# A change to a kernel

A Trainium2 kernel in Tile. Each change is traced through the code before it is run; then its result is given, and at the end why.

## The inputs

From the reference program:

~~~python
kernel_name = 'mk_xattn_ffn_d2_seqx_r8_7acc7f'
~~~

The reference program's inputs, by name, type and shape:

~~~text
x: float32 [8, 256, 128]
ctx_1024: float32 [8, 256, 128]
mask_Bx16xS2_ik1: int32 [8, 16, 256]
L0_xattn_Wq: float32 [128, 128]
L0_xattn_bq: float32 [128]
L0_xattn_Wk: float32 [128, 128]
L0_xattn_bk: float32 [128]
L0_xattn_Wv: float32 [128, 128]
L0_xattn_bv: float32 [128]
L0_ffn_W_router: float32 [128, 8]
L0_ffn_b_router: float32 [8]
L0_ffn_W1: float32 [8, 128, 512]
L0_ffn_b1: float32 [8, 512]
L0_ffn_W2: float32 [8, 512, 128]
L0_ffn_b2: float32 [8, 128]
L1_xattn_w_q: float32 [1024, 128]
L1_xattn_w_k: float32 [1024, 128]
L1_xattn_w_v: float32 [1024, 128]
L1_xattn_w_o: float32 [128, 1024]
L1_ffn_W_gate: float32 [128, 8]
L1_ffn_Wg: float32 [8, 128, 352]
L1_ffn_Wu: float32 [8, 128, 352]
L1_ffn_Wd: float32 [8, 352, 128]
~~~

## The kernel

This version passes the check below.

~~~python
import math
from contextlib import ExitStack
import concourse.bass as bass
import concourse.tile as tile
from concourse import mybir
from concourse.bass import ts
from concourse.masks import make_identity
from concourse._compat import with_exitstack
F32 = mybir.dt.float32
I32 = mybir.dt.int32
BF16 = mybir.dt.bfloat16
AF = mybir.ActivationFunctionType
ALU = mybir.AluOpType
AX = mybir.AxisListType
P = 128
B = 8
S = 256
QT = S // P
D = 128
H = 16
DK0 = 8
DK1 = 64
E = 8
FF0 = 512
FF1 = 352
G = 512
GT = G // P
NG = B * S // G
T = B * S
NT = T // P
NJ = (2 * T + E * (P - 1)) // P
ROW = D + 2
XT = T + P
NX = E * XT + E * P
NEG = -1.0e9
HUGE = 1.0e30
HH = H // 2
NS = QT * HH
LAG = 15
NC = H * DK1 // P
NU = NC // 2
NPART = 3
R_MASK = NPART * NPART * DK0
R_MAX = R_MASK + 2
R_ALL = R_MAX + NPART
VP = 32
EPS = 1e-5
CH0 = [(c * P, P) for c in range(FF0 // P)]
CH1 = [(c, min(P, FF1 - c)) for c in range(0, FF1, P)]
@with_exitstack
def kernel_body(
    ctx: ExitStack,
    tc: tile.TileContext,
    x: bass.AP,
    ctxT: bass.AP,
    hash_k: bass.AP,
    hash_q: bass.AP,
    wq0: bass.AP,
    wk0: bass.AP,
    bq0: bass.AP,
    bk0: bass.AP,
    wv0: bass.AP,
    bv0: bass.AP,
    wr0: bass.AP,
    br0: bass.AP,
    w1: bass.AP,
    b1: bass.AP,
    w2: bass.AP,
    b2: bass.AP,
    wq1: bass.AP,
    wk1: bass.AP,
    wv1: bass.AP,
    wo1: bass.AP,
    wr1: bass.AP,
    wg: bass.AP,
    wu: bass.AP,
    wd: bass.AP,
    out: bass.AP,
):
    nc = tc.nc
    cst = ctx.enter_context(tc.tile_pool(name="cst", bufs=1))
    kv = ctx.enter_context(tc.tile_pool(name="kv", bufs=2))
    wk = ctx.enter_context(tc.tile_pool(name="wk", bufs=2))
    sm = ctx.enter_context(tc.tile_pool(name="sm", bufs=2))
    dp = ctx.enter_context(tc.tile_pool(name="dp", bufs=3, space=bass.MemoryType.DRAM))
    dr = ctx.enter_context(tc.tile_pool(name="dr", bufs=1, space=bass.MemoryType.DRAM))
    ps = ctx.enter_context(tc.tile_pool(name="ps", bufs=2, space=bass.MemoryType.PSUM))
    ET = mybir.EngineType
    ctx.enter_context(tc.manual_schedule(engines={ET.PE, ET.Activation, ET.DVE, ET.SP}))
    def bank(tag, name, dt=F32):
        return ps.tile([P, 512 * 4 // mybir.dt.size(dt)], dt, tag=tag, name=name, bufs=1 if tag in ("pv", "y") else 2)
    writes = {}
    def after(dma, key):
        for w in writes.get(key, ()):
            tc.add_manual_dep(
                dma.ins, w.ins.name,
                mybir.DependencyInfo(mybir.DependencyClass.Sync, mybir.DependencyReason.DATA),
                reason="rows by index",
            )
        return dma
    def free(key, dma):
        tc.declare_no_dep(dma.ins, group=key, reason="disjoint rows")
        tc.add_to_no_dep_group(key, dma.ins)
        writes.setdefault(key, []).append(dma)
    side = []
    def tick():
        for g in list(side):
            if next(g, side) is side:
                side.remove(g)
    def drain():
        while side:
            tick()
    def load(shape, src, name, dt=F32, pool=cst, tag=None, bufs=None, eng=nc.sync):
        t = pool.tile(shape, dt, tag=tag or name, name=name, bufs=bufs)
        eng.dma_start(out=t, in_=src)
        return t
    xb = [cst.tile([P, QT, D], F32, tag=f"x{b}", name=f"x{b}") for b in range(B)]
    xt = [xb[i // QT][:, i % QT, :] for i in range(NT)]
    ct = [cst.tile([P, S], F32, tag=f"c{b}", name=f"c{b}") for b in range(B)]
    def load_x(b):
        nc.sync.dma_start(out=xb[b], in_=x[ts(b, S), :].rearrange("(t p) d -> p t d", p=P))
    def load_c(b):
        nc.sync.dma_start(out=ct[b], in_=ctxT[:, ts(b, S)])
    brow = wk.tile([1, 2, D], F32, tag="xnT4", name="brow", bufs=1)
    with nc.allow_non_contiguous_dma(reason="two rows of biases, once"):
        for i, src in enumerate((bq0, bk0)):
            nc.scalar.dma_start(
                out=brow[:, i, :].rearrange("o (d g j) -> o d g j", d=DK0, g=4),
                in_=src.rearrange("(o j z) g -> o z g j", o=1, z=32)[:, :DK0],
            )
    load_x(0)
    wq0_pad = load([P, 4, P], wq0, "wq0p", pool=wk, tag="g2", bufs=5)
    load_c(0)
    wk0_pad = load([P, 4, P], wk0, "wk0p", pool=wk, tag="g2", bufs=5)
    mask_sb = load([P, S], hash_k.rearrange("b (h s) -> (b h) s", s=S), "mask", dt=I32, pool=wk, tag="ns", bufs=4)
    load_x(1)
    load_c(1)
    wv0_sb = load([P, D], wv0, "wv0")
    bv0_sb = load([P, D], bv0.to_broadcast([P, D]), "bv0")
    load_x(2)
    load_c(2)
    wr0_sb = cst.tile([P, E], F32, tag="wr0", name="wr0")
    br0_sb = cst.tile([P, E], F32, tag="br0", name="br0")
    b2_sb = cst.tile([E, D], F32, tag="b2", name="b2")
    wr1_sb = cst.tile([P, E], F32, tag="wr1", name="wr1")
    w2_sb = cst.tile([P, E, len(CH0), D], F32, tag="w2", name="w2")
    wq1_sb = cst.tile([P, H * DK1], F32, tag="wq1", name="wq1")
    wk1_sb = cst.tile([P, H * DK1], F32, tag="wk1", name="wk1")
    wv1_sb = cst.tile([P, H * DK1], F32, tag="wv1", name="wv1")
    wo1_sb = cst.tile([P, NC, D], F32, tag="wo1", name="wo1")
    wa0 = dr.tile([E, D, FF0 + len(CH0)], F32, tag="wa0", name="wa0")
    wa1 = dr.tile([E, D, 2 * FF1], F32, tag="wa1", name="wa1")
    def put(out, in_):
        return lambda: nc.sync.dma_start(out=out, in_=in_)
    w1s = [put(wa0[e, :, :FF0], w1[e]) for e in range(E)]
    w2s = [put(w2_sb[:, e], w2[e].rearrange("(c p) d -> p c d", p=P)) for e in range(E)]
    w1s += [
        put(t[:, ts(c, 512)], src[:, ts(c, 512)])
        for c in range(2) for t, src in ((wk1_sb, wk1), (wv1_sb, wv1), (wq1_sb, wq1))
    ]
    w1s.append(put(wo1_sb, wo1.rearrange("(c p) d -> p c d", p=P)))
    later = [put(wr0_sb, wr0), put(br0_sb, br0.to_broadcast([P, E])), put(b2_sb, b2), put(wr1_sb, wr1)]
    for b in range(3, B):
        later += [lambda b=b: load_x(b), lambda b=b: load_c(b)] + w1s[:3] + w2s[:1]
        del w1s[:3], w2s[:1]
    later += w2s + w1s
    def load_packed():
        for e in range(E):
            for i, src in enumerate((wg, wu)):
                nc.sync.dma_start(out=wa1[e, :, i * FF1 : (i + 1) * FF1], in_=src[e])
                yield
    def load_later():
        for f in later:
            f()
            yield
            yield
        with nc.allow_non_contiguous_dma(reason="rows of four biases, once"):
            nc.sync.dma_start(out=wa0[:, :, FF0:], in_=b1.rearrange("p (e c) -> e p c", e=E))
        yield
        b2q = cst.tile([E, NPART, D], BF16, tag="b2q", name="b2q")
        b2r = wk.tile([E, D], F32, tag="xT", name="b2r", bufs=3)
        nc.vector.tensor_copy(b2q[:, 0, :], b2_sb)
        nc.vector.tensor_tensor(b2r, b2_sb, b2q[:, 0, :], ALU.subtract)
        nc.vector.tensor_copy(b2q[:, 1, :], b2r)
        nc.vector.tensor_tensor(b2q[:, 2, :], b2r, b2q[:, 1, :], ALU.subtract)
        yield
        for i in range(NPART):
            nc.sync.dma_start(out=b2p[i : i + 1, :], in_=b2q[:, i, :])
        for i in range(2):
            yield
            t = wk.tile([P, E, ROW], I32, tag="rows", name=f"blank{i}")
            nc.gpsimd.memset(t, 0)
            nc.gpsimd.iota(t[:, :, D : D + 1], pattern=[[P, E]], base=2 * T + i * E * P, channel_multiplier=1)
            yield
            yield
            for to in ((xs[0][E * XT :, :], xs[1][E * XT :, :]), (blank,))[i]:
                nc.sync.dma_start(out=to.rearrange("(k p) w -> p k w", p=P), in_=t.bitcast(F32))
    ident = cst.tile([P, P], F32, tag="ident", name="ident")
    make_identity(nc, ident)
    one = cst.tile([1, 1], F32, tag="one", name="one")
    nc.gpsimd.memset(one, 1.0)
    mhalf = cst.tile([P, GT], F32, tag="mhalf", name="mhalf")
    nc.gpsimd.memset(mhalf, -0.5)
    minus1 = cst.tile([P, GT], F32, tag="minus1", name="minus1")
    nc.gpsimd.memset(minus1, -1.0)
    ident_b = cst.tile([P, P], BF16, tag="identb", name="identb")
    nc.vector.tensor_copy(ident_b, ident)
    wq0_sb = cst.tile([P, D], F32, tag="wq0", name="wq0")
    wk0_sb = cst.tile([P, D], F32, tag="wk0", name="wk0")
    b2p = cst.tile([NPART, E * D], BF16, tag="b2p", name="b2p")
    xs = [dr.tile([NX, ROW], F32, tag=f"xs{l}", name=f"xs{l}") for l in range(2)]
    ys = [dr.tile([2 * T + 2 * E * P, D], F32, tag=f"ys{l}", name=f"ys{l}") for l in range(2)]
    blank = dr.tile([E * P, ROW], F32, tag="blank", name="blank")
    q9s, k9s, v0s = [], [], []
    for i in range(3):
        q9s.append(kv.tile([P, H, S], BF16, tag="q9", name=f"q9_{i}", bufs=3))
        k9s.append(kv.tile([P, H, S], BF16, tag="k9", name=f"k9_{i}", bufs=3))
    for i in range(4):
        v0s.append(kv.tile([P, QT, H, VP], F32, tag="v1", name=f"v0_{i}", bufs=4))
    ones = cst.tile([P, P], BF16, tag="ones", name="ones")
    upper = cst.tile([P, P], BF16, tag="upper", name="upper")
    dest = cst.tile([P, NT, 2], I32, tag="dest", name="dest")
    tile_no = cst.tile([P, 1], F32, tag="tno", name="tno")
    full = cst.tile([P, E, NT], F32, tag="full", name="full")
    upto = cst.tile([P, E, E], F32, tag="upto", name="upto")
    tri = cst.tile([P, S], F32, tag="tri", name="tri")
    rev = cst.tile([P, GT, E], F32, tag="rev", name="rev")
    taken = [cst.tile([P, NT + 1, E], F32, tag=f"tk{l}", name=f"tk{l}") for l in range(2)]
    minus = cst.tile([H, S], BF16, tag="minus", name="minus")
    nc.gpsimd.memset(minus, -1.0)
    def for_maxima(i):
        for r in range(R_MAX, R_ALL):
            nc.sync.dma_start(out=k9s[i][r : r + 1, :, :], in_=minus)
    def buffers(i):
        nc.gpsimd.memset(v0s[i], 0.0)
        nc.gpsimd.memset(v0s[i][:, :, :, DK0 : DK0 + 1], 1.0)
    def constants():
        nc.gpsimd.memset(v0s[3], 0.0)
        nc.gpsimd.memset(v0s[3][:, :, :, DK0 : DK0 + 1], 1.0)
        nc.gpsimd.memset(ones, 1.0)
        nc.gpsimd.affine_select(
            out=upper, in_=ones, pattern=[[1, P]], compare_op=ALU.is_gt, fill=0.0,
            base=0, channel_multiplier=-1,
        )
        nc.gpsimd.iota(dest, pattern=[[2 * P, NT], [P, 2]], base=0, channel_multiplier=1)
        nc.gpsimd.iota(tile_no, pattern=[[0, 1]], base=0, channel_multiplier=1, allow_small_or_imprecise_dtypes=True)
        nc.gpsimd.iota(
            full, pattern=[[XT, E], [P, NT]], base=0, channel_multiplier=0, allow_small_or_imprecise_dtypes=True
        )
        yield
        nc.gpsimd.memset(upto, 1.0)
        nc.gpsimd.affine_select(
            out=upto, in_=upto, pattern=[[1, E], [-1, E]], compare_op=ALU.is_ge, fill=0.0,
            base=0, channel_multiplier=0,
        )
        nc.gpsimd.memset(tri, 0.0)
        nc.gpsimd.affine_select(
            out=tri[:, P:], in_=tri[:, P:], pattern=[[-1, P]], compare_op=ALU.is_ge,
            fill=-HUGE, base=0, channel_multiplier=1,
        )
        for e in range(E):
            nc.gpsimd.memset(rev[:, :, e : e + 1], float(E - e))
        for l in range(2):
            nc.gpsimd.tensor_copy(taken[l][:, 0, :], full[:, :, 0])
        yield
    def norm_T(tiles, name, rows=None):
        n = len(tiles)
        mv = sm.tile([P, GT, 2], F32, tag="mv", name=f"mv{name}", bufs=3)
        for i, t in enumerate(tiles):
            st = sm.tile([P, 6], F32, tag="bn", name=f"st{name}_{i}", bufs=3)
            nc.vector.bn_stats(out=st, in_=t)
            nc.vector.bn_aggr(out=mv[:, i, :], in_=st)
            if i == 1 and n > 2:
                yield
        ve = sm.tile([P, GT], F32, tag="ve", name=f"ve{name}", bufs=3)
        nc.vector.tensor_scalar(ve[:, :n], mv[:, :n, 1], EPS, None, ALU.add)
        rs = sm.tile([P, GT], F32, tag="rs", name=f"rs{name}", bufs=3)
        nc.gpsimd.tensor_tensor(rs[:, :n], ve[:, :n], mhalf[:, :n], ALU.pow)
        yield
        yield
        xns = []
        for i, t in enumerate(tiles):
            if rows is None:
                xn = sm.tile([P, D], F32, tag="xn", name=f"xn{name}_{i}", bufs=4)
                to = xn
            else:
                xn = rows[:, i, 0, :D]
                to, t = rows[:, i, :, :D], t.unsqueeze(1).to_broadcast([P, 2, D])
            nc.vector.tensor_scalar(to, t, mv[:, i, 0:1], rs[:, i : i + 1], ALU.subtract, ALU.mult)
            xns.append(xn)
            if i == 1 and n > 2:
                yield
        yield
        pt = bank("pt", f"np{name}")
        for i, xn in enumerate(xns):
            nc.tensor.transpose(pt[:, ts(i, P)], xn, ident)
        xnT = wk.tile([P, n * P], F32, tag=f"xnT{n}", name=f"xnT{name}", bufs=2 if n == QT else 1)
        nc.scalar.copy(xnT, pt[:, : n * P])
        yield
        return xnT
    c0 = [{} for _ in range(B)]
    def prep0(b):
        q9, k9, v = q9s[b % 3], k9s[b % 3], v0s[b % 4]
        xnT = yield from norm_T(xt[b * QT : (b + 1) * QT], f"a{b}")
        pq = bank("pt", f"pq0_{b}")
        nc.tensor.matmul(pq[:, :S], lhsT=wq0_sb, rhs=xnT, start=True, stop=True)
        nc.tensor.matmul(pq[:, S:], lhsT=wk0_sb, rhs=ct[b], start=True, stop=True)
        f = wk.tile([P, 2, S], F32, tag="g2", name=f"qk{b}", bufs=5)
        nc.scalar.activation(f[:, 0, :], pq[:, :S], AF.Identity, bias=bqk[:, 0:1], scale=1.0 / math.sqrt(DK0))
        nc.scalar.activation(f[:, 1, :], pq[:, S:], AF.Identity, bias=bqk[:, 1:2])
        yield
        part = wk.tile([P, NPART, 2, S], BF16, tag="pT", name=f"part{b}")
        rest = wk.tile([P, 2, S], F32, tag="g2", name=f"rest{b}", bufs=5)
        eng = nc.vector if b < 2 else nc.gpsimd
        eng.tensor_copy(part[:, 0], f)
        eng.tensor_tensor(rest, f, part[:, 0], ALU.subtract)
        eng.tensor_copy(part[:, 1], rest)
        eng.tensor_tensor(part[:, 2], rest, part[:, 1], ALU.subtract)
        yield
        pv = bank("pt", f"pvp0_{b}")
        for t in range(QT):
            nc.tensor.matmul(pv[:, ts(t, D)], lhsT=ct[b][:, ts(t, P)], rhs=wv0_sb, start=True, stop=True)
        nc.vector.tensor_tensor(
            v[:, :, :, :DK0],
            pv[:, : QT * D].rearrange("p (t h d) -> p t h d", t=QT, d=DK0),
            bv0_sb.rearrange("p (h d) -> p h d", d=DK0).unsqueeze(1).to_broadcast([P, QT, H, DK0]),
            ALU.add,
        )
        yield
        for _ in range(6 if b >= 2 else 0):
            yield
        for t, k in ((q9, 0), (k9, 2)):
            for i in range(2):
                nc.sync.dma_start(
                    out=t[R_MASK + i : R_MASK + i + 1, :, :], in_=mrow[b * H : (b + 1) * H, k + i, :]
                )
            yield
        rows = dp.tile([2, R_MASK, H, S], BF16, tag="rows", name=f"rows{b}")
        for n, by in ((0, "(i j d) h s -> j (d h) i s"), (1, "(i j d) h s -> i (d h) j s")):
            to = rows[n].rearrange(by, i=NPART, j=NPART)
            eng = nc.scalar if b == 0 and n == 1 else nc.sync
            for i in range(NPART):
                eng.dma_start(out=to[i], in_=part[:, :, n, :])
                if b > 1 and i:
                    yield
        nc.sync.dma_start(out=q9[:R_MASK, :, :], in_=rows[0])
        nc.sync.dma_start(out=k9[:R_MASK, :, :], in_=rows[1])
        yield
    def scores(b, i):
        if i == 0:
            c0[b]["mx"] = sm.tile([P, QT, H], F32, tag="mx", name=f"mx{b}", bufs=3)
        u, qt = divmod(i, QT)
        sc = bank("sc", f"sc{b}_{i}").rearrange("p (h s) -> p h s", s=S)
        for k in range(2):
            h = 2 * u + k
            nc.tensor.matmul(
                sc[:, k, :], lhsT=q9s[b % 3][:R_MAX, h, ts(qt, P)], rhs=k9s[b % 3][:R_MAX, h, :],
                start=True, stop=True,
            )
        nc.vector.tensor_reduce(c0[b]["mx"][:, qt, 2 * u : 2 * u + 2], sc, AX.X, ALU.max)
    def maxima(b, hf):
        mx = c0[b]["mx"][:, :, ts(hf, HH)]
        m3 = sm.tile([P, QT, NPART, HH], BF16, tag="m3", name=f"m3_{b}_{hf}")
        rest = sm.tile([P, QT, HH], F32, tag="mrest", name=f"mrest{b}_{hf}")
        nc.vector.tensor_copy(m3[:, :, 0, :], mx)
        nc.vector.tensor_tensor(rest, mx, m3[:, :, 0, :], ALU.subtract)
        nc.vector.tensor_copy(m3[:, :, 1, :], rest)
        nc.vector.tensor_tensor(m3[:, :, 2, :], rest, m3[:, :, 1, :], ALU.subtract)
        yield
        pm = bank("pt", f"pm{b}_{hf}", BF16)
        for qt in range(QT):
            nc.tensor.transpose(
                pm[: NPART * HH, ts(qt, P)], m3[:, qt].rearrange("p r h -> p (r h)"), ident_b
            )
        mT = sm.tile([NPART * HH, S], BF16, tag="mT", name=f"mT{b}_{hf}")
        nc.scalar.copy(mT, pm[: NPART * HH, :S])
        yield
        for r in range(NPART):
            nc.sync.dma_start(
                out=q9s[b % 3][R_MAX + r : R_MAX + r + 1, ts(hf, HH), :], in_=mT[ts(r, HH), :]
            )
        yield
    def probs(b, h):
        st = bank("st", f"st{b}_{h}")
        for t in range(QT):
            nc.tensor.matmul(
                st[:, ts(t, S)], lhsT=k9s[b % 3][:R_ALL, h, ts(t, P)], rhs=q9s[b % 3][:R_ALL, h, :],
                start=True, stop=True,
            )
        if h % 4 == 0:
            c0[b][h // 4] = wk.tile([P, 4, QT, S], F32, tag="pr", name=f"pT0_{b}_{h}", bufs=3)
        pT = c0[b][h // 4][:, h % 4]
        nc.scalar.activation(pT.rearrange("p t s -> p (t s)"), st, AF.Exp)
    def values0(b, g):
        if g % 2 == 0:
            c0[b]["o"] = bank(("pv", "y")[g // 2], f"o0_{b}_{g}").rearrange("p (g s) -> p g s", s=S)
        for t in range(QT):
            for j in range(4):
                h = 4 * g + j
                nc.tensor.matmul(
                    c0[b]["o"][32 * j : 32 * j + VP, g % 2, :], lhsT=v0s[b % 4][:, t, h, :],
                    rhs=c0[b][g][:, j, t, :], start=(t == 0), stop=(t == QT - 1),
                )
    def finish0(b, hf):
        o = c0[b]["o"].rearrange("p g s -> p (g s)")
        oT = wk.tile([P, 2, S], F32, tag="g2", name=f"oT0_{b}_{hf}", bufs=5)
        nc.scalar.copy(oT.rearrange("p g s -> p (g s)"), o)
        yield
        pt = bank("pt", f"po0_{b}_{hf}")
        for t in range(QT):
            for i in range(2):
                nc.tensor.transpose(pt[:, ts(2 * t + i, P)], oT[:, i, ts(t, P)], ident)
        o = pt.rearrange("p (a z) -> p a z", z=VP)
        rd = sm.tile([P, H], F32, tag="rd", name=f"rd{b}_{hf}")
        nc.vector.reciprocal(rd, o[:, :, DK0])
        on = sm.tile([P, H, DK0], F32, tag="on", name=f"on{b}_{hf}")
        nc.vector.tensor_tensor(on, o[:, :, :DK0], rd.unsqueeze(2).to_broadcast([P, H, DK0]), ALU.mult)
        yield
        w = HH * DK0
        xi = xb[b][:, :, ts(hf, w)]
        nc.vector.tensor_tensor(xi, xi, on.rearrange("p (t h) d -> p t (h d)", t=QT), ALU.add)
    def route(l, t0, GT, eng=nc.vector):
        name = f"{l}_{t0}"
        wr, br = ((wr0_sb, br0_sb), (wr1_sb, None))[l]
        tiles = slice(t0, t0 + GT)
        rows = wk.tile([P, G // P, 2, ROW], F32, tag="rows", name=f"rows{name}")[:, :GT]
        nc.gpsimd.tensor_copy(rows[:, :, :, D].bitcast(I32), dest[:, tiles, :])
        xnT = yield from norm_T(xt[tiles], f"r{name}", rows)
        pl = bank("pt", f"pl{name}")
        for i in range(GT):
            nc.tensor.matmul(pl[:, ts(i, E)], lhsT=xnT[:, ts(i, P)], rhs=wr, start=True, stop=True)
        def s8(tag):
            return sm.tile([P, GT, E], F32, tag=tag + str(GT), name=f"{tag}{name}", bufs=1)
        def s1(tag):
            return sm.tile([P, GT], F32, tag=tag + str(GT), name=f"{tag}{name}", bufs=1)
        def over(t):
            return t.unsqueeze(2).to_broadcast([P, GT, E])
        lg = s8("lg")
        logits = pl[:, : GT * E].rearrange("p (t e) -> p t e", e=E)
        if br is None:
            nc.vector.tensor_copy(lg, logits)
        else:
            nc.vector.tensor_tensor(lg, logits, br.unsqueeze(1).to_broadcast([P, GT, E]), ALU.add)
        oh = sm.tile([P, 2, GT, E], F32, tag=f"oh{GT}", name=f"oh{name}", bufs=1)
        def first_max(src, k):
            m, cand, c = s1(f"m{k}"), s8(f"ca{k}"), s1(f"c{k}")
            nc.vector.tensor_reduce(m, src, AX.X, ALU.max)
            nc.vector.tensor_tensor(cand, src, over(m), ALU.is_equal)
            nc.vector.tensor_tensor(cand, cand, rev[:, :GT], ALU.mult)
            nc.vector.tensor_reduce(c, cand, AX.X, ALU.max)
            nc.vector.tensor_tensor(oh[:, k], rev[:, :GT], over(c), ALU.is_equal)
            return m
        m1 = first_max(lg, 0)
        yield
        rest = s8("rest")
        nc.vector.scalar_tensor_tensor(rest, oh[:, 0], -HUGE, lg, ALU.mult, ALU.add)
        m2 = first_max(rest, 1)
        both = sm.tile([P, GT, E], BF16, tag=f"both{GT}", name=f"both{name}")
        eng.tensor_tensor(both, oh[:, 0], oh[:, 1], ALU.add)
        d, ex = s1("d"), s1("ex")
        eng.tensor_tensor(d, m2, m1, ALU.subtract)
        nc.scalar.activation(ex, d, AF.Exp)
        yield
        pr = bank("pt", f"pr{name}")[:, : 2 * GT * E].rearrange("p (a t e) -> p a t e", a=2, e=E)
        for a, m in enumerate((upper, ones)):
            nc.tensor.matmul(
                pr[:, a].rearrange("p t e -> p (t e)"), lhsT=m, rhs=both.rearrange("p t e -> p (t e)"),
                start=True, stop=True,
            )
        if eng is nc.gpsimd:
            seen = sm.tile([P, 2, GT, E], F32, tag=f"seen{GT}", name=f"seen{name}", bufs=1)
            nc.scalar.copy(seen, pr)
            pr = seen
        for i in range(GT):
            k = t0 + i
            eng.tensor_tensor(taken[l][:, k + 1, :], taken[l][:, k, :], pr[:, 1, i, :], ALU.add)
        rank = s8("rank")
        eng.tensor_tensor(rank, pr[:, 0], taken[l][:, tiles, :], ALU.add)
        slot = sm.tile([P, 2, GT, E], F32, tag=f"slot{GT}", name=f"slot{name}", bufs=1)
        eng.tensor_tensor(slot, oh, rank.unsqueeze(1).to_broadcast([P, 2, GT, E]), ALU.mult)
        at = sm.tile([P, 2, GT], F32, tag=f"at{GT}", name=f"at{name}", bufs=1)
        if eng is nc.vector:
            eng.tensor_reduce(at, slot, AX.X, ALU.add)
        else:
            for n in (4, 2, 1):
                to = at.unsqueeze(3) if n == 1 else slot[:, :, :, :n]
                eng.tensor_tensor(to, slot[:, :, :, :n], slot[:, :, :, n : 2 * n], ALU.add)
        ati = sm.tile([P, 2, GT], I32, tag=f"ati{GT}", name=f"ati{name}", bufs=2)
        eng.tensor_copy(ati, at)
        eng.tensor_scalar(d, ex, 1.0, None, ALU.add)
        if eng is nc.vector:
            eng.reciprocal(rows[:, :, 0, D + 1], d)
        else:
            eng.tensor_tensor(rows[:, :, 0, D + 1], d, minus1[:, :GT], ALU.pow)
        eng.tensor_tensor(rows[:, :, 1, D + 1], ex, rows[:, :, 0, D + 1], ALU.mult)
        for i in range(GT):
            for k in range(2):
                to = bass.IndirectOffsetOnAxis(ap=ati[:, k, i : i + 1], axis=0)
                free(
                    f"xs{l}",
                    nc.gpsimd.indirect_dma_start(
                        out=xs[l][:, :], out_offset=to, in_=rows[:, i, k, :], in_offset=None
                    ),
                )
    def table(l):
        n = taken[l][:, NT, :]
        last = sm.tile([P, E], I32, tag="last", name=f"last{l}")
        nc.vector.tensor_copy(last, n)
        has = sm.tile([P, E, NT], F32, tag="has", name=f"has{l}", bufs=1)
        nc.vector.tensor_tensor(has, n.unsqueeze(2).to_broadcast([P, E, NT]), full, ALU.is_gt)
        nt = sm.tile([P, E], F32, tag="nt", name=f"nt{l}")
        nc.vector.tensor_reduce(nt, has, AX.X, ALU.add)
        cum = sm.tile([P, E, E], F32, tag="cum", name=f"cum{l}", bufs=1)
        nc.vector.tensor_tensor(cum, nt.unsqueeze(1).to_broadcast([P, E, E]), upto, ALU.mult)
        end = sm.tile([P, E], F32, tag="end", name=f"end{l}")
        nc.vector.tensor_reduce(end, cum, AX.X, ALU.add)
        past = sm.tile([P, 2, E], F32, tag="past", name=f"past{l}")
        nc.vector.tensor_scalar(past[:, 0, :], end, tile_no, None, ALU.is_le)
        nc.vector.tensor_tensor(past[:, 1, :], past[:, 0, :], nt, ALU.mult)
        ek = sm.tile([P, 2], F32, tag="ek", name=f"ek{l}")
        nc.vector.tensor_reduce(ek, past, AX.X, ALU.add)
        k = sm.tile([P, 2], F32, tag="k", name=f"k{l}")
        nc.vector.tensor_scalar(k[:, 0:1], ek[:, 1:2], tile_no, -float(P), ALU.subtract, ALU.mult)
        tab = sm.tile([P, 2], I32, tag="tab", name=f"tab{l}")
        nc.vector.scalar_tensor_tensor(tab[:, 1:2], ek[:, 0:1], float(XT), k[:, 0:1], ALU.mult, ALU.add)
        nc.vector.tensor_scalar(tab[:, 0:1], ek[:, 0:1], float(E - 1), None, ALU.min)
        for i in range(E):
            eng = (nc.sync, nc.scalar)[i % 2]
            row = eng.value_load(last[0:1, i : i + 1], min_val=0, max_val=NX - P)
            free(f"xs{l}", eng.dma_start(out=xs[l][bass.ds(row, P), :], in_=blank[ts(i, P), :]))
        return tab
    def experts(l, tab):
        ch = (CH0, CH1)[l]
        w2nd = second[l].rearrange("p e c d -> p (e c d)")
        regs, tiles = {}, {}
        def look_up(j):
            def get(i, eng, hi):
                return nc.values_load(
                    tab[j : j + 1, i : i + 1], engines=(eng,), min_val=0, max_val=hi,
                    skip_runtime_bounds_check_because="table() keeps it in range for any counts",
                )
            e, row, pe = get(0, ET.SP, E - 1), get(1, ET.SP, NX - P), get(0, ET.PE, E - 1)
            regs[j] = (e, row, pe)
        def fetch(j):
            e, row, _ = regs[j]
            xj = wk.tile([P, ROW], F32, tag="xj", name=f"xj{l}_{j}", bufs=10)
            after(nc.sync.dma_start(out=xj, in_=xs[l][bass.ds(row, P), :]), f"xs{l}")
            src = (wa0, wa1)[l]
            if j % 2 == 0:
                tiles["w"] = wk.tile([P, 2, 2 * FF1], F32, tag="pr", name=f"wj{l}_{j}", bufs=3)
            wj = tiles["w"][:, j % 2, : src.shape[2]]
            nc.sync.dma_start(out=wj, in_=src[bass.ds(e, 1), :, :].rearrange("o p w -> p (o w)"))
            tiles[j] = {"x": xj, "w": wj}
        def flip(j):
            pt = bank("pt", f"px{l}_{j}")[:, :P]
            nc.tensor.transpose(pt, tiles[j]["x"][:, :D], ident)
            xT = wk.tile([P, P], F32, tag="xT", name=f"xT{l}_{j}", bufs=3)
            (nc.vector.tensor_copy if l == 0 else nc.scalar.copy)(xT, pt)
            tiles[j]["xT"] = xT
        def hidden(j):
            xT, wj = tiles[j]["xT"], tiles[j]["w"]
            if l == 0:
                hs, phs = [], []
                for z in range(2):
                    hs.append(wk.tile([P, 2, P], F32, tag="g2", name=f"h{l}_{j}_{z}", bufs=5))
                    phs.append(bank(("sc", "st")[z], f"ph{l}_{j}_{z}"))
                    for i in range(2):
                        o = (2 * z + i) * P
                        nc.tensor.matmul(phs[z][:, ts(i, P)], lhsT=wj[:, o : o + P], rhs=xT, start=True, stop=True)
                for i in range(2):
                    bias = [wj[:, FF0 + c : FF0 + c + 1] for c in (i, 2 + i)]
                    nc.scalar.activation(hs[0][:, i, :], phs[0][:, ts(i, P)], AF.Relu, bias=bias[0])
                    nc.vector.tensor_scalar(hs[1][:, i, :], phs[1][:, ts(i, P)], bias[1], 0.0, ALU.add, ALU.max)
                tiles[j]["h"] = [hs[c // 2][:, c % 2, :] for c in range(len(ch))]
                return
            h = wk.tile([P, len(ch), P], F32, tag="g2", name=f"h{l}_{j}", bufs=5)
            ph = bank("sc", f"ph{l}_{j}")
            for c, (o, n) in enumerate(ch):
                nc.tensor.matmul(ph[:n, ts(c, P)], lhsT=wj[:, o : o + n], rhs=xT, start=True, stop=True)
            pu = bank("st", f"pu{l}_{j}")
            for c, (o, n) in enumerate(ch):
                nc.tensor.matmul(pu[:n, ts(c, P)], lhsT=wj[:, FF1 + o : FF1 + o + n], rhs=xT, start=True, stop=True)
            k, n = len(ch) - 1, ch[-1][1]
            s = wk.tile([P, len(ch), P], F32, tag="ns", name=f"s{l}_{j}", bufs=4)
            for part, cols in ((slice(0, P), slice(0, k)), (slice(0, n), slice(k, k + 1))):
                a = slice(cols.start * P, cols.stop * P)
                nc.scalar.activation(s[part, cols, :].rearrange("p c s -> p (c s)"), ph[part, a], AF.Silu)
                nc.vector.tensor_tensor(
                    h[part, cols, :].rearrange("p c s -> p (c s)"),
                    s[part, cols, :].rearrange("p c s -> p (c s)"), pu[part, a], ALU.mult,
                )
            tiles[j]["h"] = [h[:, c, :] for c in range(len(ch))]
        def result(j):
            t = tiles.pop(j)
            e = regs.pop(j)[2]
            y = bank(("y", "pv")[j % 2], f"y{l}_{j}")[:, :D]
            if l == 0:
                nc.tensor.matmul(y, lhsT=ones[:NPART, :], rhs=b2p[:, bass.ds(e * D, D)], start=True, stop=False)
            for c, (o, n) in enumerate(ch):
                nc.tensor.matmul(
                    y, lhsT=t["h"][c][:n, :], rhs=w2nd[:n, bass.ds(e * (len(ch) * D) + c * D, D)],
                    start=(l == 1 and c == 0), stop=(c == len(ch) - 1),
                )
            yj = wk.tile([P, D], F32, tag="yj", name=f"yj{l}_{j}", bufs=3)
            nc.vector.tensor_scalar(yj, y, t["x"][:, D + 1 : D + 2], None, ALU.mult)
            to = bass.IndirectOffsetOnAxis(ap=t["x"][:, D : D + 1].bitcast(I32), axis=0)
            free(f"ys{l}", nc.gpsimd.indirect_dma_start(out=ys[l][:, :], out_offset=to, in_=yj, in_offset=None))
        ahead = 4
        for j in range(ahead):
            look_up(j)
        for j in range(ahead):
            fetch(j)
        flip(0)
        for j in range(NJ + 1):
            if j + ahead < NJ:
                look_up(j + ahead)
            if j < NJ:
                hidden(j)
            if j + 1 < NJ:
                flip(j + 1)
            if j >= 1:
                result(j - 1)
            if j + ahead < NJ:
                fetch(j + ahead)
            tick()
    def combine(l, b):
        tag, bufs = ("pr", 3) if l == 1 or b < 2 else ("xnT4", 1)
        y = wk.tile([P, QT, 2, D], F32, tag=tag, name=f"yy{l}_{b}", bufs=bufs)
        src = ys[l][ts(b, 2 * S), :].rearrange("(a p) d -> p a d", p=P)
        after(nc.sync.dma_start(out=y.rearrange("p t k d -> p (t k) d"), in_=src), f"ys{l}")
        yield
        eng = nc.gpsimd if l == 1 and b % 3 == 2 else nc.vector
        eng.tensor_tensor(y[:, :, 0, :], y[:, :, 0, :], y[:, :, 1, :], ALU.add)
        eng.tensor_tensor(xb[b], xb[b], y[:, :, 0, :], ALU.add)
        if l == 1:
            nc.sync.dma_start(out=out[ts(b, S), :].rearrange("(t p) d -> p t d", p=P), in_=xb[b])
    c1 = [{} for _ in range(B)]
    def project(b, w, which):
        c = c1[b]
        pb = bank("pt", f"p{which}1_{b}_{w}")
        if which == "v":
            hf, t = divmod(w, 2)
            if t == 0:
                c["v", hf] = kv.tile([P, QT, 512], F32, tag="v1", name=f"v1_{b}_{hf}", bufs=4)
            nc.tensor.matmul(pb, lhsT=ct[b][:, ts(t, P)], rhs=wv1_sb[:, ts(hf, 512)], start=True, stop=True)
            nc.vector.tensor_copy(c["v", hf][:, t, :], pb)
            return
        if w == 0:
            c[which] = kv.tile([P, NC, S], F32, tag=which + "9", name=f"{which}1_{b}", bufs=3)
        for i in range(2):
            wt, src = (wk1_sb, ct[b]) if which == "k" else (wq1_sb, c["xnT"])
            nc.tensor.matmul(pb[:, ts(i, S)], lhsT=wt[:, ts(2 * w + i, P)], rhs=src, start=True, stop=True)
        to = c[which][:, 2 * w : 2 * w + 2, :].rearrange("p c s -> p (c s)")
        if which == "k":
            nc.vector.tensor_copy(to, pb)
        else:
            nc.scalar.activation(to, pb, AF.Copy, scale=1.0 / math.sqrt(DK1))
    def enter1(b):
        yield from combine(0, b)
        c1[b]["xnT"] = yield from norm_T(xt[b * QT : (b + 1) * QT], f"b{b}")
    def keys_values(b):
        for w in range(NU):
            project(b, w, "k")
            yield
            project(b, w, "v")
            yield
    units = [{} for _ in range(B * NU)]
    def scores1(k):
        b, w = divmod(k, NU)
        u = units[k]
        u["s"] = {}
        for a in range(2):
            c = 2 * w + a
            for r in range(2):
                u["s"][a, r] = bank(("sc", "st")[a], f"s1_{k}_{a}_{r}")
            for qt, n in ((1, S), (0, P)):
                for r in range(2):
                    rows = slice(DK1 * r, DK1 * (r + 1))
                    nc.tensor.matmul(
                        u["s"][a, r][:, (1 - qt) * S : (1 - qt) * S + n],
                        lhsT=c1[b]["q"][rows, c, ts(qt, P)], rhs=c1[b]["k"][rows, c, :n],
                        start=True, stop=True,
                    )
        u["sum"] = sm.tile([P, 8], F32, tag="sum", name=f"sum{k}", bufs=4)
        u["p"] = wk.tile([P, 4, S + P], F32, tag="pr", name=f"p1_{k}", bufs=3)
    def least(k, i):
        u = units[k]
        s = u["s"][divmod(i, 2)]
        ns = wk.tile([P, S + P], F32, tag="ns", name=f"ns{k}_{i}", bufs=4)
        nm = sm.tile([P, 2], F32, tag="nm", name=f"nm{k}_{i}", bufs=4)
        for a, (o, n) in enumerate(((0, S), (S, P))):
            nc.vector.tensor_tensor_reduce(
                out=ns[:, o : o + n], in0=s[:, o : o + n], in1=tri[:, S - n :], scale=-1.0, scalar=3.0e38,
                op0=ALU.add, op1=ALU.min, accum_out=nm[:, a : a + 1],
            )
        u["n", i] = (ns, nm)
    def exps(k, i):
        u = units[k]
        ns, nm = u.pop(("n", i))
        p = u["p"][:, i, :]
        for a, (o, n) in enumerate(((0, S), (S, P))):
            nc.scalar.activation(
                p[:, o : o + n], ns[:, o : o + n], AF.Exp, bias=nm[:, a : a + 1], scale=-1.0,
                accum_out=u["sum"][:, 2 * i + a : 2 * i + a + 1],
            )
    def normalise(k):
        u = units[k]
        rd = sm.tile([P, 8], F32, tag="rd1", name=f"rd1_{k}", bufs=2)
        nc.vector.reciprocal(rd, u["sum"])
        rd = rd.rearrange("p (i a) -> p i a", a=2)
        for a, (o, n) in enumerate(((0, S), (S, P))):
            p = u["p"][:, :, o : o + n]
            nc.gpsimd.tensor_tensor(p, p, rd[:, :, a : a + 1].to_broadcast([P, 4, n]), ALU.mult)
    def flip1(k, z):
        u = units[k]
        if z == 0:
            u["pT"] = wk.tile([P, 12, P], F32, tag="pT", name=f"pT1_{k}", bufs=2)
        pt = bank("pt", f"pt1_{k}_{z}")
        for n in range(4):
            i, m = divmod(4 * z + n, 3)
            nc.tensor.transpose(pt[:, ts(n, P)], u["p"][:, i, (S, 0, P)[m] :][:, :P], ident)
        to = u["pT"][:, 4 * z : 4 * z + 4, :].rearrange("p a q -> p (a q)")
        (nc.vector.tensor_copy if z == 1 else nc.scalar.copy)(to, pt)
    def values1(k):
        b, w = divmod(k, NU)
        u = units[k]
        o = bank("pv", f"o1_{k}").rearrange("p (a s) -> p a s", s=S)
        v = c1[b]["v", w // 2]
        for a in range(2):
            for t in range(QT):
                for r in range(2):
                    i = 2 * a + r
                    cols = ts(4 * (w % 2) + i, DK1)
                    pT = u["pT"][:, 3 * i + 2 * t : 3 * i + 2 + t, :].rearrange("p a q -> p (a q)")
                    nc.tensor.matmul(
                        o[DK1 * r : DK1 * (r + 1), a, t * P :], lhsT=v[:, t, cols], rhs=pT,
                        start=(t == 0), stop=True, skip_group_check=True,
                    )
        oT = wk.tile([P, 2, S], F32, tag="g2", name=f"oT1_{k}", bufs=5)
        nc.vector.tensor_copy(oT.rearrange("p a s -> p (a s)"), o.rearrange("p a s -> p (a s)"))
        c1[b].setdefault("oT", []).append(oT)
    def output(b, qt):
        y = bank("y", f"y1_{b}_{qt}")[:, :D]
        for c in range(NC):
            nc.tensor.matmul(
                y, lhsT=c1[b]["oT"][c // 2][:, c % 2, ts(qt, P)], rhs=wo1_sb[:, c, :],
                start=(c == 0), stop=(c == NC - 1),
            )
        xi = xt[b * QT + qt]
        nc.vector.tensor_tensor(xi, y, xi, ALU.add)
    def attention1():
        n = B * NU
        for k in range(n + 4):
            b, w = divmod(k, NU)
            here, flips = k < n, 0 <= k - 2 < n
            if here:
                scores1(k)
                if w == NU - 2 and b + 3 < B:
                    side.append(enter1(b + 3))
            if 0 <= k - 1 < n:
                normalise(k - 1)
            nxt = b + 1 < B and here
            for z in range(3):
                if flips:
                    flip1(k - 2, z)
                if here:
                    least(k, z)
                if nxt:
                    project(b + 1, w, "kvq"[z])
                if here:
                    exps(k, z)
            bo, wo = divmod(k - 6, NU)
            tick()
            if here:
                least(k, 3)
            if 0 <= bo < B and wo in (0, 1):
                output(bo, wo)
                if wo == 1 and (bo % 2 == 1 or bo == B - 2) and bo + 1 < B:
                    m = QT if bo == B - 2 else GT
                    side.append(route(1, QT * (bo + 1) - m, m))
            if flips:
                values1(k - 2)
            if here:
                exps(k, 3)
    for t, pad in ((wq0_sb, wq0_pad), (wk0_sb, wk0_pad)):
        nc.gpsimd.tensor_copy(
            t.rearrange("p (d h) -> p h d", h=H),
            pad.rearrange("p g (j z) -> p (g j) z", z=32)[:, :, :DK0],
        )
    bqk = cst.tile([P, 2], F32, tag="bqk", name="bqk")
    pb = bank("pt", "pb")
    for i in range(2):
        nc.tensor.matmul(pb[:, i : i + 1], lhsT=brow[:, i, :], rhs=one, start=True, stop=True)
    nc.vector.tensor_scalar(bqk[:, 0:1], pb[:, 0:1], 1.0 / math.sqrt(DK0), None, ALU.mult)
    nc.vector.tensor_copy(bqk[:, 1:2], pb[:, 1:2])
    mrow = wk.tile([P, 4, S], BF16, tag="ns", name="mrow", bufs=4)
    first = prep0(0)
    next(first)
    next(first)
    next(first)
    nc.vector.tensor_scalar(mrow[:, 0, :], mask_sb, NEG, None, ALU.mult)
    nc.vector.tensor_scalar(mrow[:, 1, :], mask_sb, -NEG, NEG, ALU.mult, ALU.add)
    nc.vector.tensor_scalar(mrow[:, 2, :], mask_sb, -1.0, 1.0, ALU.mult, ALU.add)
    nc.vector.tensor_copy(mrow[:, 3, :], mask_sb)
    side.append(first)
    tick()
    tick()
    for i in range(3):
        buffers(i)
    tick()
    side.append(prep0(1))
    drain()
    for i in range(3):
        for_maxima(i)
    side += [constants(), load_later()]
    for n in range(NS * B + LAG + 24):
        b, i = divmod(n, NS)
        if n < NS * B:
            scores(b, i)
        if 0 <= n - LAG < H * B:
            probs(*divmod(n - LAG, H))
        g, r = divmod(n - LAG - 5, 4)
        if r == 0 and 0 <= g < 4 * B:
            values0(*divmod(g, 4))
            if g % 2:
                side.append(finish0(g // 4, g % 4 // 2))
        if i in (HH, 0) and HH <= n <= NS * B:
            side.append(maxima((n - 1) // NS, 1 if i == 0 else 0))
        if i == 2 and b + 2 < B:
            side.append(prep0(b + 2))
        if i == 6 and b in (3, 5, 7):
            side.append(route(0, 2 * (b - 3), GT, nc.gpsimd))
        if n == NS * B + 6:
            side.append(route(0, NT - 2 * QT, QT))
        if n == NS * B + 8:
            side.append(keys_values(0))
        tick()
    second = {0: w2_sb}
    side.append(route(0, NT - QT, QT))
    drain()
    experts(0, table(0))
    second[1] = cst.tile([P, E, len(CH1), D], F32, tag="w2", name="wd")
    side += [enter1(0), enter1(1)]
    drain()
    for w in range(NU):
        project(0, w, "q")
    side.append(enter1(2))
    tick()
    tick()
    side.append(load_packed())
    for c, (o, m) in enumerate(CH1):
        nc.sync.dma_start(out=second[1][:m, :, c, :], in_=wd[:, o : o + m, :].rearrange("e p d -> p e d"))
    attention1()
    side.append(route(1, NT - QT, QT))
    drain()
    experts(1, table(1))
    for b in range(B):
        side.append(combine(1, b))
    drain()
def _layout(inputs):
    import numpy as np
    a = {k: np.asarray(v) for k, v in inputs.items()}
    def heads0(w):
        t = np.zeros((D, 4, 4, 32), w.dtype)
        t[..., :DK0] = w.T.reshape(D, 4, 4, DK0)
        return t.reshape(D, 4, P)
    def bias0(v):
        t = np.zeros((4, 32, 4), v.dtype)
        t[:, :DK0, :] = v.reshape(4, 4, DK0).transpose(1, 2, 0)
        return t.reshape(P, 4)
    mask = a["mask_Bx16xS2_ik1"]
    laid = {
        "x": a["x"].reshape(B * S, D),
        "ctxT": a["ctx_1024"].reshape(B * S, D).T,
        "hash_k": mask.reshape(B, H * S),
        "hash_q": mask.reshape(B, H, QT, P).transpose(3, 0, 2, 1).reshape(P, B * QT * H),
        "wq0": heads0(a["L0_xattn_Wq"]),
        "wk0": heads0(a["L0_xattn_Wk"]),
        "bq0": bias0(a["L0_xattn_bq"]),
        "bk0": bias0(a["L0_xattn_bk"]),
        "wv0": a["L0_xattn_Wv"].T,
        "bv0": a["L0_xattn_bv"].reshape(1, D),
        "wr0": a["L0_ffn_W_router"],
        "br0": a["L0_ffn_b_router"].reshape(1, E),
        "w1": a["L0_ffn_W1"],
        "b1": a["L0_ffn_b1"].reshape(E, FF0 // P, P).transpose(2, 0, 1).reshape(P, -1),
        "w2": a["L0_ffn_W2"],
        "b2": a["L0_ffn_b2"],
        "wq1": a["L1_xattn_w_q"].T,
        "wk1": a["L1_xattn_w_k"].T,
        "wv1": a["L1_xattn_w_v"].T,
        "wo1": a["L1_xattn_w_o"].T,
        "wr1": a["L1_ffn_W_gate"],
        "wg": a["L1_ffn_Wg"],
        "wu": a["L1_ffn_Wu"],
        "wd": a["L1_ffn_Wd"],
    }
    return {k: np.ascontiguousarray(v) for k, v in laid.items()}
def kernel(**inputs):
    import concourse.bacc as _bacc
    from concourse.bass_utils import run_bass_kernel_spmd as _run
    nc = _bacc.Bacc("TRN2", target_bir_lowering=False, num_devices=1)
    arrays, args = {}, []
    for name, v in _layout(inputs).items():
        arrays[f"in_{name}"] = v
        args.append(nc.dram_tensor(f"in_{name}", v.shape, mybir.dt.from_np(v.dtype), kind="ExternalInput").ap())
    args.append(nc.dram_tensor("out_0", (B * S, D), F32, kind="ExternalOutput").ap())
    with tile.TileContext(nc) as tc:
        kernel_body(tc, *args)
    r = _run(nc, [arrays], core_ids=[0])
    return r.results[0]["out_0"].reshape(B, S, D)
~~~

## The check

Each version is built for the chip and then run in the instruction-level simulator with its race detector on. The run must end, and the outputs must be finite and agree with the reference within bounds. A version can fail by a data race, a semaphore race, a deadlock, NaN or inf, wrong values, a read of memory that it has not written, or a refusal by the build. The simulator fills memory that was never written with NaN and refuses most reads of bytes that still belong to an earlier tile. Tile gives a tile its slot at its first write; tiles of one tag take their slots in the order in which the code first writes them, while other ready work may be reordered; a deadlock over slots is found when the kernel is built. The race detector takes semaphore waits and drains, with what follows from them, as order. Queue order serves between TensorE's matmuls and transposes, except in the row-tile case below; on another engine it does not order a compute instruction's write after an earlier compute instruction's read, whatever the distance. It also counts as data races, when nothing orders them, two engines on one PSUM bank and 32-partition quadrant, reads included; two matmuls from different row tiles of one tiling mode into one bank and quadrant; and two Pool instructions in which different Q7 cores both read or both write the same 16 partitions, the cores being counted from each operand's start partition. A wait on an engine's compute instruction covers its earlier compute instructions. Most reads of SBUF or PSUM bytes last written under another tensor's name are refused, padding included.

## Change 1, to the kernel above

~~~diff
--- before.py
+++ after.py
@@ -87,7 +87,11 @@
     ps = ctx.enter_context(tc.tile_pool(name="ps", bufs=2, space=bass.MemoryType.PSUM))
     ET = mybir.EngineType
     ctx.enter_context(tc.manual_schedule(engines={ET.PE, ET.Activation, ET.DVE, ET.SP}))
+    third = ["pt", "pt", "y"]
     def bank(tag, name, dt=F32):
+        if tag == "any":
+            third.append(third.pop(0))
+            tag = third[-1]
         return ps.tile([P, 512 * 4 // mybir.dt.size(dt)], dt, tag=tag, name=name, bufs=1 if tag in ("pv", "y") else 2)
     writes = {}
     def after(dma, key):
@@ -207,7 +211,8 @@
     nc.vector.tensor_copy(ident_b, ident)
     wq0_sb = cst.tile([P, D], F32, tag="wq0", name="wq0")
     wk0_sb = cst.tile([P, D], F32, tag="wk0", name="wk0")
-    b2p = cst.tile([NPART, E * D], BF16, tag="b2p", name="b2p")
+    b2p = cst.tile([P, E * D], BF16, tag="b2p", name="b2p")
+    nc.gpsimd.memset(b2p, 0.0)
     xs = [dr.tile([NX, ROW], F32, tag=f"xs{l}", name=f"xs{l}") for l in range(2)]
     ys = [dr.tile([2 * T + 2 * E * P, D], F32, tag=f"ys{l}", name=f"ys{l}") for l in range(2)]
     blank = dr.tile([E * P, ROW], F32, tag="blank", name="blank")
@@ -232,8 +237,10 @@
         for r in range(R_MAX, R_ALL):
             nc.sync.dma_start(out=k9s[i][r : r + 1, :, :], in_=minus)
     def buffers(i):
-        nc.gpsimd.memset(v0s[i], 0.0)
-        nc.gpsimd.memset(v0s[i][:, :, :, DK0 : DK0 + 1], 1.0)
+        nc.vector.memset(v0s[i], 0.0)
+        nc.vector.memset(v0s[i][:, :, :, DK0 : DK0 + 1], 1.0)
+    for i in range(3):
+        buffers(i)
     def constants():
         nc.gpsimd.memset(v0s[3], 0.0)
         nc.gpsimd.memset(v0s[3][:, :, :, DK0 : DK0 + 1], 1.0)
@@ -335,12 +342,21 @@
                     out=t[R_MASK + i : R_MASK + i + 1, :, :], in_=mrow[b * H : (b + 1) * H, k + i, :]
                 )
             yield
+        if b == 0:
+            queues = [nc.sync, nc.scalar, nc.sync, nc.scalar, nc.gpsimd]
+            for i in range(NPART):
+                for j in range(NPART):
+                    r = (i * NPART + j) * DK0
+                    for n, t in ((0, q9), (1, k9)):
+                        queues.append(queues.pop(0))
+                        queues[-1].dma_start(out=t[r : r + DK0, :, :], in_=part[:, (i, j)[n], n, :])
+            yield
+            return
         rows = dp.tile([2, R_MASK, H, S], BF16, tag="rows", name=f"rows{b}")
         for n, by in ((0, "(i j d) h s -> j (d h) i s"), (1, "(i j d) h s -> i (d h) j s")):
             to = rows[n].rearrange(by, i=NPART, j=NPART)
-            eng = nc.scalar if b == 0 and n == 1 else nc.sync
             for i in range(NPART):
-                eng.dma_start(out=to[i], in_=part[:, :, n, :])
+                nc.sync.dma_start(out=to[i], in_=part[:, :, n, :])
                 if b > 1 and i:
                     yield
         nc.sync.dma_start(out=q9[:R_MASK, :, :], in_=rows[0])
@@ -456,9 +472,9 @@
         nc.vector.scalar_tensor_tensor(rest, oh[:, 0], -HUGE, lg, ALU.mult, ALU.add)
         m2 = first_max(rest, 1)
         both = sm.tile([P, GT, E], BF16, tag=f"both{GT}", name=f"both{name}")
-        eng.tensor_tensor(both, oh[:, 0], oh[:, 1], ALU.add)
+        nc.vector.tensor_tensor(both, oh[:, 0], oh[:, 1], ALU.add)
         d, ex = s1("d"), s1("ex")
-        eng.tensor_tensor(d, m2, m1, ALU.subtract)
+        nc.vector.tensor_tensor(d, m2, m1, ALU.subtract)
         nc.scalar.activation(ex, d, AF.Exp)
         yield
         pr = bank("pt", f"pr{name}")[:, : 2 * GT * E].rearrange("p (a t e) -> p a t e", a=2, e=E)
@@ -495,6 +511,8 @@
         eng.tensor_tensor(rows[:, :, 1, D + 1], ex, rows[:, :, 0, D + 1], ALU.mult)
         for i in range(GT):
             for k in range(2):
+                if eng is nc.gpsimd:
+                    yield
                 to = bass.IndirectOffsetOnAxis(ap=ati[:, k, i : i + 1], axis=0)
                 free(
                     f"xs{l}",
@@ -595,7 +613,7 @@
             e = regs.pop(j)[2]
             y = bank(("y", "pv")[j % 2], f"y{l}_{j}")[:, :D]
             if l == 0:
-                nc.tensor.matmul(y, lhsT=ones[:NPART, :], rhs=b2p[:, bass.ds(e * D, D)], start=True, stop=False)
+                nc.tensor.matmul(y, lhsT=ones, rhs=b2p[:, bass.ds(e * D, D)], start=True, stop=False)
             for c, (o, n) in enumerate(ch):
                 nc.tensor.matmul(
                     y, lhsT=t["h"][c][:n, :], rhs=w2nd[:n, bass.ds(e * (len(ch) * D) + c * D, D)],
@@ -637,7 +655,7 @@
     c1 = [{} for _ in range(B)]
     def project(b, w, which):
         c = c1[b]
-        pb = bank("pt", f"p{which}1_{b}_{w}")
+        pb = bank("any", f"p{which}1_{b}_{w}")
         if which == "v":
             hf, t = divmod(w, 2)
             if t == 0:
@@ -710,12 +728,13 @@
         rd = rd.rearrange("p (i a) -> p i a", a=2)
         for a, (o, n) in enumerate(((0, S), (S, P))):
             p = u["p"][:, :, o : o + n]
-            nc.gpsimd.tensor_tensor(p, p, rd[:, :, a : a + 1].to_broadcast([P, 4, n]), ALU.mult)
+            eng = nc.vector if k == B * NU - 1 and a == 1 else nc.gpsimd
+            eng.tensor_tensor(p, p, rd[:, :, a : a + 1].to_broadcast([P, 4, n]), ALU.mult)
     def flip1(k, z):
         u = units[k]
         if z == 0:
             u["pT"] = wk.tile([P, 12, P], F32, tag="pT", name=f"pT1_{k}", bufs=2)
-        pt = bank("pt", f"pt1_{k}_{z}")
+        pt = bank("any", f"pt1_{k}_{z}")
         for n in range(4):
             i, m = divmod(4 * z + n, 3)
             nc.tensor.transpose(pt[:, ts(n, P)], u["p"][:, i, (S, 0, P)[m] :][:, :P], ident)
@@ -740,7 +759,7 @@
         nc.vector.tensor_copy(oT.rearrange("p a s -> p (a s)"), o.rearrange("p a s -> p (a s)"))
         c1[b].setdefault("oT", []).append(oT)
     def output(b, qt):
-        y = bank("y", f"y1_{b}_{qt}")[:, :D]
+        y = bank("pv", f"y1_{b}_{qt}")[:, :D]
         for c in range(NC):
             nc.tensor.matmul(
                 y, lhsT=c1[b]["oT"][c // 2][:, c % 2, ts(qt, P)], rhs=wo1_sb[:, c, :],
@@ -759,6 +778,11 @@
                     side.append(enter1(b + 3))
             if 0 <= k - 1 < n:
                 normalise(k - 1)
+            bo, wo = divmod(k - 6, NU)
+            if 0 <= bo < B and wo in (0, 1):
+                output(bo, wo)
+                if wo == 1 and bo + 1 < B:
+                    side.append(route(1, QT * bo, QT))
             nxt = b + 1 < B and here
             for z in range(3):
                 if flips:
@@ -769,19 +793,14 @@
                     project(b + 1, w, "kvq"[z])
                 if here:
                     exps(k, z)
-            bo, wo = divmod(k - 6, NU)
             tick()
             if here:
                 least(k, 3)
-            if 0 <= bo < B and wo in (0, 1):
-                output(bo, wo)
-                if wo == 1 and (bo % 2 == 1 or bo == B - 2) and bo + 1 < B:
-                    m = QT if bo == B - 2 else GT
-                    side.append(route(1, QT * (bo + 1) - m, m))
             if flips:
                 values1(k - 2)
             if here:
                 exps(k, 3)
+            tick()
     for t, pad in ((wq0_sb, wq0_pad), (wk0_sb, wk0_pad)):
         nc.gpsimd.tensor_copy(
             t.rearrange("p (d h) -> p h d", h=H),
@@ -805,8 +824,6 @@
     side.append(first)
     tick()
     tick()
-    for i in range(3):
-        buffers(i)
     tick()
     side.append(prep0(1))
     drain()
~~~

### Trace

1. Hunks in order.
 - `third` and the new "any" branch in `bank`: rotates PSUM tags pt, pt, y. "y" has bufs=1.
 - `b2p`: grows from 3 to 128 partitions, with a Pool memset to 0.
 - `buffers`: memsets move from Pool to DVE and run earlier, on `v0s[0..2]`.
 - `prep0`, b == 0: 18 SBUF-to-SBUF DMAs on three queues replace the DRAM bounce through `rows`.
 - `route`: `both` and `d` are now computed on DVE; a yield precedes each scatter when `eng` is Pool.
 - `result`: lhsT becomes all 128 partitions of `ones`.
 - `project`, `flip1`: tag "any" instead of "pt". `output`: "pv" instead of "y".
 - `normalise`: the last unit's second half goes to DVE.
 - `attention1`: `output` moves earlier, `route` goes per two tiles, an extra `tick()` is added.
 - The old `buffers` call is removed.

2. `b2p`. Previously [3, 1024] bf16, 2048 bytes per partition; a [128, 1024] tile has the same bytes per partition, so space does not grow. The memset writes all 128 partitions, then `nc.sync.dma_start(out=b2p[i : i + 1, :], ...)` rewrites rows 0..2; Tile orders the overlapping write. Is the K=128 product the same? Rows 3..127 are zero and `ones` is [P, P], filled by `nc.gpsimd.memset(ones, 1.0)`. The sum is the same three parts. Closed.

3. `buffers`. `v0s` is made just above the new loop, and `R_MAX` and the rest are globals. First writes of tag "v1" go v0s[0], [1], [2] on DVE, then v0s[3] in `constants()`. `prep0` later overwrites columns :DK0 on DVE, a Tile-tracked write. A fp32 SBUF memset is legal on DVE. Closed.

4. Direct DMAs for b = 0. The old bounce for n=0 used "(i j d) h s -> j (d h) i s", so row (i, j, d) receives part i; for n=1 it receives part j. New code: `part[:, (i, j)[n], n, :]` with r = (3i+j)*8. First trip i=j=0: rows 0..7. Middle trip i=1, j=1: r=32, rows 32..39. Last trip i=j=2: r=64, rows 64..71, ending at R_MASK=72. Sizes: 8*16*256 = 32768 = 128*256. Destination partitions come from the leading dim of 8, and source partitions from the leading dim of 128, so as written no later dim steps partitions. The source partition d*16+h matches the (d h) order of `wq0_sb`. Mask rows 72 and 73 are disjoint. How the builder pairs the [8, 16, 256] side with the [128, 256] side is not printed, so that part is left open. All readers are in `scores(0, ...)`, and Tile supplies their waits.

5. `route`. `oh`, `m1` and `m2` are DVE results in SBUF, so `both` and `d` on DVE are legal. The added yields sit between scatters. `rows` and `ati` are held across them. Do the last scatters precede `table(0)`? `drain()` runs all of `side` before `experts(0, table(0))`. Closed.

6. The "any" rotation. The list starts ["pt", "pt", "y"]. Call 1 gives pt, call 2 pt, call 3 y, call 4 pt, call 5 pt, call 6 y. The first caller is `project`, whose first use is `keys_values(0)`, put on `side` at `n == NS * B + 8`. With H=16, HH=8, QT=2: NS=16 and NS*B=128, so this happens at n=136. NC=8 and NU=4, so the generator makes eight projections, one per tick.
 - n=136: k, w=0, pt.
 - n=137: v, w=0, pt.
 - n=138: k, w=1, y.
 - n=139: v, w=1, pt.
 - n=140: k, w=2, pt.
 - n=141: v, w=2, y.

7. Who else holds "y" then? `values0`: `c0[b]["o"] = bank(("pv", "y")[g // 2], ...)` when g is even, and the same tile is used for the next g. It is called when (n-20) is a multiple of 4, with global index (n-20)/4. Batch 7 covers global 28..31: n=132 (g=0, "pv"), n=136 (g=1), n=140 (g=2, takes "y"), n=144 (g=3, writes `c0[b]["o"][..., 1, :]` of that same "y" tile). `finish0(7, 1)` is appended at n=144 and copies the tile out in that iteration's tick.
 So `o0_7_2` owns the one "y" slot from its first matmul at n=140 until the copy at n=144.

8. Is call 3 at n=138 safe? The previous owner of "y" is batch 6's g=2: global 26 at n=124, completed by global 27 at n=128, with `finish0` copying in the tick of n=128. At n=138 the slot is free once that copy ends. `project` then copies `pb` out on DVE, and `o0_7_2` at n=140 waits for that copy. Closed.

9. Call 6 at n=141: does it find the slot released? The first write of `pv1_0_2` is the matmul `nc.tensor.matmul(pb, lhsT=ct[b]..., rhs=wv1_sb...)`. It needs "y" with bufs=1. The earlier tile `o0_7_2` still has accessors to come: the four-head matmuls of `values0(7, 3)` at n=144 and the `finish0` copy after them. Could PE run those first? `tc.manual_schedule(engines={ET.PE, ET.Activation, ET.DVE, ET.SP})` covers PE, so PE follows the written order: the n=141 projection stands ahead of the n=144 matmuls. First writes under one tag also follow code order, so no other slot order is available.
 The chain: the projection matmul waits for release of `o0_7_2`; the release waits for the g=3 matmuls; those stand behind the projection matmul on the same queue. That is a cycle.

10. Could a tick shift the count? `tick()` advances each generator once per n, and nothing between n=136 and n=141 calls `drain()`. No other "any" caller runs earlier, as `flip1` is reached only in `attention1()`. `route(0, NT - 2 * QT, QT)` uses "pt". The count stands at six on n=141.

11. Remaining places. `output` on "pv" in `attention1`: each `output` tile is filled and read in one call, and `values1` likewise copies its tile out at once, so no open tile is interleaved there. The same holds for "any" in `flip1`. For k=31, `normalise` sends only its S..S+P range to DVE, disjoint columns of `p` that Tile tracks. `route(1, QT * bo, QT)` for bo = 0..6 covers tiles 0..13, and the final call covers 14 and 15. These close.

12. Weighing. The slot cycle on "y" at n=141 follows from fixed counts and manual PE order, so it occurs on every schedule and is met at build time, ahead of any simulation. The DMA shapes of step 4 are the only other open point, and weaker. The forecast is a deadlock over the single "y" slot.

Verdict before the run: it deadlocks (chance of passing: 4 in 100).

### Result

The version deadlocked.

~~~text
DeadlockException: Deadlock detected!
Tile pv1_0_2_2824 (needed by I-2826, InstMatmult from kernel.py::663) is waiting for a slot of tag 'y' of pool 'ps' (bufs=1); all of that tag's slots are held by o0_7_2_2779.
Tile rows1_2_5795 (needed by I-5796, InstTensorCopy from kernel.py::443) is waiting for a slot of tag 'rows' of pool 'wk' (bufs=2); all of that tag's slots are held by rows0_14_2859, rows1_0_5336.
If the tiles on a line above must be live at the same time, raise bufs= for their tag or give some of them another tag.
  line 925, in kernel: with tile.TileContext(nc) as tc:
~~~

## Trying a fix

Steps 6 to 9 found it: pv1_0_2 wants the single 'y' slot that o0_7_2 holds until g=3. The rows line follows from that stall. The same slip awaits tag xnT2: per-two-tile routes add a third live tile to two slots, so both places are mended.

~~~diff
--- before.py
+++ after.py
@@ -302,5 +302,6 @@
         for i, xn in enumerate(xns):
             nc.tensor.transpose(pt[:, ts(i, P)], xn, ident)
-        xnT = wk.tile([P, n * P], F32, tag=f"xnT{n}", name=f"xnT{name}", bufs=2 if n == QT else 1)
+        tag, bufs = ("xnT2", 2) if rows is None else ("xnT4", 1)
+        xnT = wk.tile([P, n * P], F32, tag=tag, name=f"xnT{name}", bufs=bufs)
         nc.scalar.copy(xnT, pt[:, : n * P])
         yield
@@ -656,5 +657,5 @@
     def project(b, w, which):
         c = c1[b]
-        pb = bank("any", f"p{which}1_{b}_{w}")
+        pb = bank("any" if b else "pt", f"p{which}1_{b}_{w}")
         if which == "v":
             hf, t = divmod(w, 2)
~~~

Batch 0 projections stay on pt, so no rotating tile meets values0. At k=8 batches 3 and 4 hold both xnT2 slots; the route copy now takes xnT4. It is read at k=9, before the yy tile at k=10, and space does not grow. The eighteen direct DMAs, pairing [8, 16, 256] with [128, 256], remain the main risk, then an unseen race. Chance of passing: 80 in 100.

The patched version passed the check.

The pass confirms that both hunks together satisfy the check; the patched version was not run on a chip. Keeping batch 0 off "y" cures the slot cycle. It gives up the rotation for twelve projections, of which the four "q" ones, after `experts(0, table(0))`, did not need the exception. The `xnT4` hunk was not tested alone: the crowding at k=8 is read from the code, and no run reported it. The direct DMAs passed with it.

## Why change 1 failed

The rule comes from Tile's slot order, `bufs=1` and the manual order of PE: a first write that waits on PE for the only slot must not stand ahead of PE work that the holder's release still needs. Before the change `project` always used "pt", and only `values0` used "y" in that loop.

By the same rule, not shown by a run alone, a third live `xnT2` tile would stall: the route's copy on the manually ordered Activation queue at k=8 precedes batch 3's last "q" projection at k=11, and the scalar copies of batch 3's "q" projections from k=9 on stand behind it. Four-tile routes used `xnT4`, which kept them out of those two slots.

On a chip. The build stops while the instructions are being ordered, so no program exists and nothing reaches a chip.

The trace in hindsight. The forecast was right. Step 9 decided it, using the counts of steps 6 and 7.

Step 12 is likely false in "the only other open point". Two-tile routes also moved from tag `xnT4` to `xnT2`; with `enter1(4)` appended at k=6, its fifth tick falls at k=8, where the route's fourth tick asks for a third tile of two slots. Step 11's "These close" checked only which tiles the routes cover. That cycle was never run by itself; the patched version puts every route's `xnT` on `xnT4` and so lacks it.

The DMA pairing left open in step 4 stays in the patched version, so the pass settles it for the check. Step 4 is false in "All readers are in `scores(0, ...)`": `probs(0, h)` also reads rows `:R_ALL` of `k9s[0]` and `q9s[0]`. Tile supplies the waits for those reads too, so nothing changes in the forecast.

To carry over. When a change rotates a short-lived tile onto a single-slot PSUM tag under a manually ordered PE, list which tile already holds that slot across several loop trips, and check whether any use that its release still needs is written on PE after the new tile's first matmul, or waits for work that is. Where a tag's name is built from a size, as in `xnT{n}`, recount its live tiles when a caller changes that size.
